# A change to a kernel

A Trainium2 kernel in Tile. Each change is traced through the code before it is run; then its result is given, and at the end why.

## The inputs

From the reference program:

~~~python
kernel_name = 'mk_perceiver_d2_seqx_r2_9aad09'
~~~

The reference program's inputs, by name, type and shape:

~~~text
x: float32 [16, 64, 512]
ctx_512: float32 [16, 1601, 256]
L0_xattn_Wq: float32 [512, 512]
L0_xattn_bq: float32 [512]
L0_xattn_Wk: float32 [256, 512]
L0_xattn_bk: float32 [512]
L0_xattn_Wv: float32 [256, 512]
L0_xattn_bv: float32 [512]
L0_xattn_Wo: float32 [512, 512]
L0_xattn_bo: float32 [512]
L0_attn_W_logA: float32 [16, 1, 32]
L0_attn_b_logA: float32 [16, 1]
L0_attn_W_XBC: float32 [16, 160, 32]
L0_attn_b_XBC: float32 [16, 160]
L0_attn_W_gate: float32 [16, 32, 32]
L0_attn_b_gate: float32 [16, 32]
L0_attn_W_out: float32 [512, 512]
L0_attn_b_out: float32 [512]
L0_ffn_router_w: float32 [16, 512]
L0_ffn_router_b: float32 [16]
L0_ffn_w1: float32 [2048, 512]
L0_ffn_b1: float32 [2048]
L0_ffn_w2: float32 [512, 2048]
L0_ffn_b2: float32 [512]
L1_xattn_Wq: float32 [512, 512]
L1_xattn_bq: float32 [512]
L1_xattn_Wk: float32 [256, 512]
L1_xattn_bk: float32 [512]
L1_xattn_Wv: float32 [256, 512]
L1_xattn_bv: float32 [512]
L1_attn_Wq: float32 [512, 64]
L1_attn_Wk: float32 [512, 64]
L1_attn_Wv: float32 [512, 512]
L1_ffn_w_gate: float32 [1536, 512]
L1_ffn_w_up: float32 [1536, 512]
L1_ffn_w_down: float32 [512, 1536]
~~~

## The kernel

This version passes the check below. Parts that the changes do not touch are left out, as marked.

~~~python
import math
from contextlib import ExitStack
import concourse.bass as bass
import concourse.tile as tile
from concourse import mybir
from concourse._compat import with_exitstack
from concourse.masks import make_identity
F32 = mybir.dt.float32
AF = mybir.ActivationFunctionType
ALU = mybir.AluOpType
AX = mybir.AxisListType
PSUM = bass.MemoryType.PSUM
P = 128
B, LQ, D = 16, 64, 512
NT = B * LQ
G = NT // P
LK, CD = 1601, 256
KC = (LK + P - 1) // P
FULL = (KC - 1) * P
KQ = ((0, 401), (401, 400), (801, 400), (1201, 400))
KB = ((0, 512), (512, 512), (1024, 512), (1536, 65))
NBLK, TOPK = 16, 4
FI = 1536
FC = FI // P
LN_EPS = 1e-5
NEG = -1.0e30
NORM0 = {18: (0,), 19: (1,), 20: (2,), 21: (3,), 27: (4,), 28: (5,)}
NPREP = 31
RND = 12582912.0
QMAX = 32767.0
C_BQ0, C_BK0, C_BB, C_BC, C_BG, C_B1, C_BQ1, C_BK1, NCOL = 0, 4, 8, 16, 24, 28, 44, 48, 52
R_BV0, R_BO0, R_BX, R_BOUT, R_B2, R_BV1, R_BA, R_RB, NROW = (
    0, 512, 1024, 1536, 2048, 2560, 3072, 3088, 3104)
def nkeys(c):
    return min(P, LK - c * P)
@with_exitstack
def perceiver_kernel(ctx: ExitStack, tc: tile.TileContext, x_d, ctxT_d, ctx_d, cols_d, rows_d,
# ... lines 38 to 41 left out
    def pool(stack, name, bufs=1, side="left", **kw):
        return stack.enter_context(
            tc.tile_pool(name=name, bufs=bufs, side=side, reuse_waits="tile", **kw))
    def mm(out, lhsT, rhs, start=True, stop=True):
        pe.matmul(out, lhsT=lhsT, rhs=rhs, start=start, stop=stop)
    turn = [0]
    def evac(out, in_):
        turn[0] += 1
        if turn[0] % 2:
            v.tensor_copy(out, in_)
        else:
            s.copy(out, in_)
    const = pool(ctx, "const")
    small = pool(ctx, "small", bufs=4)
    x = const.tile([P, G, D], F32, name="x", tag="x")
    cols = const.tile([P, NCOL], F32, name="cols", tag="cols")
    nc.sync.dma_start(out=cols, in_=cols_d)
    ident = const.tile([P, P], F32, name="ident", tag="ident")
    make_identity(nc, ident)
    eps = const.tile([P, 1], F32, name="eps", tag="eps")
    gp.memset(eps, LN_EPS)
    def col(at, n=1):
        return cols[:, at:at + n]
# ... lines 65 to 67 left out
    def load_w(name, src):
        n = src.shape[1]
        t = wpool.tile([P, n], F32, name=name, tag="w", padded_shape=[P, 2080])
        nc.sync.dma_start(out=t, in_=src)
        return t
    wkv0 = wpool.tile([P, 2048], F32, name="wkv0", tag="w", padded_shape=[P, 2080])
    nc.sync.dma_start(out=wkv0[:, :1024], in_=wkv0_d[:, :1024])
    rows = rpool.tile([P, NROW], F32, name="rows", tag="rows")
    def row(at, n=D):
        return rows[:, at:at + n]
    xnT = const.tile([P, 4, NT], F32, name="xnT", tag="xnT")
    lnp = pool(ctx, "lnp", bufs=2)
    st = const.tile([P, G, 6], F32, name="st", tag="st")
    mv = const.tile([P, G, 2], F32, name="mv", tag="mv")
    rstd = const.tile([P, G], F32, name="rstd", tag="rstd")
    def free(ins):
        return ins
    def ln_stats(g, pin=free):
        pin(v.bn_stats(st[:, g, :], x[:, g, :]))
        pin(v.bn_aggr(mv[:, g, :], st[:, g, :]))
    def ln_scale(g0, g1, pin=free):
        pin(s.activation(rstd[:, g0:g1], mv[:, g0:g1, 1], AF.Sqrt, bias=eps))
        pin(v.reciprocal(rstd[:, g0:g1], rstd[:, g0:g1]))
    def ln_norm(g, pin=free, xn=None):
        if xn is None:
            xn = lnp.tile([P, D], F32, name="xn", tag="xn")
        pin(v.tensor_scalar(xn, x[:, g, :], mv[:, g, 0:1], rstd[:, g:g + 1],
                            ALU.subtract, ALU.mult))
        return xn
    def ln_transpose(g, xn, ps_pool, pin=free, dst=None, seen=None):
        ps = ps_pool.tile([P, 4, P], F32, name="ps", tag="mm")
        for c in range(4):
            pin(pe.transpose(ps[:, c, :], xn[:, c * P:(c + 1) * P], ident))
        dst = xnT if dst is None else dst
        pin(s.copy(dst[:, :, g * P:(g + 1) * P], ps))
        if seen is not None:
            seen(g, ps)
    def ln_out(g, ps_pool, **kw):
        ln_transpose(g, ln_norm(g), ps_pool, **kw)
    def add_rows(bias, g0=0, g1=G):
        for g in range(g0, g1):
            gp.tensor_tensor(x[:, g, :], x[:, g, :], bias, ALU.add)
    dram = pool(ctx, "dram", space=bass.MemoryType.DRAM)
    grid = [dram.tile([P, 512], F32, name=f"grid{n}", tag=f"grid{n}") for n in range(3 * FC)]
# ... lines 112 to 116 left out
    def piece_load(n, prep):
        w = prep.tile([P, 16, 32], F32, name="w", tag="wraw")
        raw[n] = (w, prep.tile([P, 16], F32, name="wsc", tag="wsc"),
                  prep.tile([P, 16], F32, name="winv", tag="winv"))
        nc.sync.dma_start(out=w, in_=pieces[n].rearrange("p (b i) -> p b i", b=16))
    def piece_scale(n, pin=free):
        w, sc, inv = raw[n]
        pin(v.tensor_reduce(sc, w, AX.X, ALU.max, apply_absolute_value=True))
        pin(v.tensor_scalar(sc, sc, 1.0 / 7.0, 1e-12, ALU.mult, ALU.max))
        pin(v.reciprocal(inv, sc))
        pin(gp.tensor_tensor(w, w, inv.unsqueeze(2).to_broadcast([P, 16, 32]), ALU.mult))
    def piece_round(n, pin=free):
        w = raw[n][0]
        pin(v.tensor_scalar(w, w, RND, RND, ALU.add, ALU.subtract))
    def piece_store(n, pin=free):
        w, sc, inv = raw.pop(n)
        pin(gp.tensor_tensor(w, w, sc.unsqueeze(2).to_broadcast([P, 16, 32]), ALU.mult))
        nc.sync.dma_start(out=grid[n], in_=w.rearrange("p b i -> p (b i)"))
    with ExitStack() as st1:
# ... lines 136 to 139 left out
        def load_ctx(b):
            ctxT[b] = ctxp.tile([P, 2, LK], F32, name="ctxT", tag="ctxT")
            nc.sync.dma_start(out=ctxT[b], in_=ctxT_d[b].rearrange("(c p) k -> p c k", p=P))
        ones = qop.tile([P, P], F32, name="ones", tag="ones")
# ... lines 144 to 147 left out
        pin = tc.keep_in_program_order
        def pmm(out, lhsT, rhs, start=True, stop=True):
            pin(pe.matmul(out, lhsT=lhsT, rhs=rhs, start=start, stop=stop))
        kts, vts, sts, first, rms, nms, accs, avs = {}, {}, {}, {}, {}, {}, {}, {}
        def k_proj(u, i, z):
            b, c = u // 2, 2 * (u % 2) + i
            o, n = KQ[z]
            if z == 0:
                kts[u, i] = ktp.tile([P, LK], F32, name="kt", tag="kt")
            ps = ps_mm.tile([P, 512], F32, name="ps", tag="mm")
            for d in range(2):
                pmm(ps[:, :n], wkv0[:, 0, d, c * P:(c + 1) * P], ctxT[b][:, d, o:o + n],
                    d == 0, d == 1)
            pin(s.activation(kts[u, i][:, o:o + n], ps[:, :n], AF.Identity, bias=col(C_BK0 + c)))
        def v_proj(u, k):
            n = nkeys(k)
            b, e = u // 2, 256 * (u % 2)
            t = vts[u, k] = vp.tile([P, 256], F32, name="vt", tag="vt")
            ps = ps_mm.tile([P, 256], F32, name="ps", tag="mm")
            for i in range(2):
                pmm(ps[:n, :], ctxT[b][:, i, k * P:k * P + n], wkv0[:, 1, i, e:e + 256],
                    i == 0, i == 1)
            pin(v.tensor_tensor(t[:n, :], ps[:n, :], row(R_BV0 + e, 256)[:n, :], ALU.add))
        def flat(u):
            return sts[u]
        def by_head(t):
            return t.rearrange("p (r i j q) -> p r j i q", r=2, i=2, j=2)
        def scores(u, g):
            ks = range(4 * g, 4 * g + 4)
            last = KC - 1
            if g == 0:
                sts[u] = stp.tile([P, KC, 512], F32, name="st", tag="st")
            st = sts[u]
            sc = [ps_sc.tile([P, 4, 2 * P], F32, name="sc", tag=f"sc{r}") for r in range(2)]
            def one_chunk(out, k):
                n = nkeys(k)
                for i in range(2):
                    for r in range(2):
                        rows_ = slice(64 * r, 64 * r + 64)
                        pmm(out[r][:n, i * P:(i + 1) * P],
                            kts[u, i][rows_, k * P:k * P + n], qds[u % 2][rows_, i, :])
            for k in ks:
                one_chunk([sc[r][:, k - ks[0], :] for r in range(2)], k)
            if last == ks[-1] + 1:
                tail = [ps_mx.tile([P, 2 * P], F32, name="scl", tag="mx"),
                        ps_mm.tile([P, 2 * P], F32, name="scl", tag="mm")]
                one_chunk(tail, last)
            def keep(r):
                pin(s.copy(st[:, ks[0]:ks[-1] + 1, r * 256:(r + 1) * 256], sc[r]))
# ... lines 197 to 212 left out
        def diagonal(u):
            b, c = u // 2, 2 * (u % 2)
            for j in range(4):
                r = slice(32 * j, 32 * j + 32)
                pin(gp.tensor_copy(qds[u % 2][r, :, (j % 2) * LQ:(j % 2 + 1) * LQ],
                                   qo[r, c:c + 2, b * LQ:(b + 1) * LQ]))
        def first_max(u, r):
            if r == 0:
                rms[u] = mxp.tile([P, 2, 512], F32, name="rm", tag="rm")
            half = slice(r * 256, (r + 1) * 256)
            pin(v.tensor_tensor(rms[u][:, :, half], sts[u][:, 0:2, half], first[u][r][:, 2:4, :],
                                ALU.max))
        def last_max(u):
            k = KC - 1
            m = nkeys(k)
            pin(v.tensor_tensor(rms[u][:m, 0], rms[u][:m, 0], sts[u][:m, k, :], ALU.max))
            pin(v.tensor_tensor(rms[u][:, 0], rms[u][:, 0], rms[u][:, 1], ALU.max))
        def maxima(u):
            ps = ps_mx.tile([P, 4, P], F32, name="mt", tag="mx")
            for j in range(4):
                pin(pe.transpose(ps[:, j, :], rms[u][:, 0, j * P:(j + 1) * P], ident))
            nms[u] = mxp.tile([P, 4], F32, name="nm", tag="nm", bufs=2)
            pin(v.tensor_reduce(nms[u], ps, AX.X, ALU.max, negate=True))
        def shift(u):
            nb = ps_mx.tile([P, 4, P], F32, name="nb", tag="mx")
            for j in range(4):
                pin(pe.transpose(nb[:, j, :], nms[u][:, j:j + 1].to_broadcast([P, P]), ident))
            nb = nb.rearrange("p j e -> p (j e)")
            f = flat(u)
            for k in range(0, KC, 2):
                n = min(2, KC - k)
                m = nkeys(k + n - 1)
                pin(v.tensor_tensor(f[:m, k:k + n, :], f[:m, k:k + n, :],
                                    nb[:m].unsqueeze(1).to_broadcast([m, n, 512]), ALU.add))
        def exps(u, k):
# ... lines 248 to 253 left out
            if k == 2:
                accs[u] = mxp.tile([P, 2, 512], F32, name="acc", tag="acc")
                pin(gp.tensor_tensor(accs[u], f[:, 0:2, :], f[:, 2:4, :], ALU.add))
            elif 2 < k and n == 2:
                pin(gp.tensor_tensor(accs[u], accs[u], f[:, k:k + 2, :], ALU.add))
            elif n == 1:
                pin(gp.tensor_tensor(accs[u][:m, 0], accs[u][:m, 0], f[:m, k, :], ALU.add))
        def attend(u, i):
            st = sts[u]
            if i == 0:
                avs[u] = ps_av.tile([P, 2, 2, LQ], F32, name="av", tag="av")
            for k in range(KC):
                n = nkeys(k)
                for j in range(4):
                    e = (4 * i + j) * 32
                    pmm(avs[u][32 * j:32 * j + 32, 0, i, :], vts[u, k][:n, e:e + 32],
                        by_head(st[:n, k, :])[:, j // 2, j % 2, i, :], k == 0, k == KC - 1)
        def attend_chunk(u, k):
            st = sts[u]
            n = nkeys(k)
            if k == 0:
                t = ps_sc.tile([P, 2, 512], F32, name="av", tag="sc0")
                avs[u] = [t[:, 0, 0:LQ], t[:, 1, 0:LQ],
                          ps_sc.tile([P, 2, LQ], F32, name="av", tag="sc1")]
            for i in range(2):
                for j in range(4):
                    e = (4 * i + j) * 32
                    pmm(avs[u][i][32 * j:32 * j + 32, :], vts[u, k][:n, e:e + 32],
                        by_head(st[:n, k, :])[:, j // 2, j % 2, i, :], k == 0, k == KC - 1)
            for j in range(4):
                pmm(avs[u][2][32 * j:32 * j + 32, :, :], ones[:n, 0:32],
                    by_head(st[:n, k, :])[:, j // 2, j % 2, :, :], k == 0, k == KC - 1)
        def sum_up(u, t):
            for j in range(4):
                pmm(avs[u][32 * j:32 * j + 32, 1, :, :], ones[:, 0:32],
                    by_head(t)[:, j // 2, j % 2, :, :])
        def divide(u):
            b, hf = u // 2, u % 2
            rs = mxp.tile([P, 2, LQ], F32, name="rs", tag="rs")
            pin(v.reciprocal(rs, avs[u][:, 1]))
            pin(v.tensor_tensor(qo[:, 2 * hf:2 * hf + 2, b * LQ:(b + 1) * LQ], avs[u][:, 0], rs,
                                ALU.mult))
        def project(g, *between):
            po = ps_mm.tile([P, 512], F32, name="ps", tag="mm")
            for i in range(4):
                pmm(po, qo[:, i, g * P:(g + 1) * P], wo0[:, i, :], i == 0, i == 3)
                if i < len(between):
                    between[i]()
            pin(v.tensor_tensor(x[:, g, :], x[:, g, :], po, ALU.add))
        U = 2 * B
        ctxT[0] = ctxp.tile([P, 2, LK], F32, name="ctxT", tag="ctxT")
        for z, (o, n) in enumerate(KQ):
            nc.sync.dma_start(out=ctxT[0][:, :, o:o + n], in_=ctxT_d[0, :, o:o + n].rearrange(
                "(c p) k -> p c k", p=P))
# ... lines 308 to 318 left out
        with ExitStack() as stq:
            xtp = pool(stq, "xtp0")
            psq = pool(stq, "psq0", bufs=4, space=PSUM)
            xn0 = xtp.tile([P, 4, NT], F32, name="xn0", tag="xn0")
# ... lines 323 to 325 left out
            for g in range(G):
                ln_out(g, psq, dst=xn0)
            for h in range(2):
                for e in range(4):
                    ps = psq.tile([P, 512], F32, name="ps", tag="mm")
# ... lines 331 to 333 left out
                    v.tensor_scalar(qo[:, e, h * 512:(h + 1) * 512], ps, col(C_BQ0 + e),
                                    1.0 / math.sqrt(32), ALU.add, ALU.mult)
        wo0 = wpool.tile([P, 4, D], F32, name="wo0", tag="w", padded_shape=[P, 4, 520])
        for m in range(4):
# ... lines 338 to 346 left out
        qds = [mxp.tile([P, 2, P], F32, name="qd", tag=f"qd{i}") for i in range(2)]
# ... lines 348 to 352 left out
        for u in range(U + 1):
            old, new = u >= 1, u < U
            k_at = iter(range(0, KC, 2))
            def next_exps(n):
                for _ in range(n if old else 0):
                    exps(u - 1, next(k_at))
            def next_k(i, z):
                if old and new:
                    k_proj(u, i, z)
            def next_v(*ks):
                for k in ks:
                    v_proj(u, k)
# ... lines 365 to 368 left out
            if u < G:
                pin(gp.tensor_tensor(x[:, u, :], x[:, u, :], row(R_BO0), ALU.add))
            normed = [(g, ln_norm(g, pin)) for g in NORM0.get(u, ())]
            next_k(0, 0)
            if old and new:
                maxima(u - 1)
            next_k(0, 1)
            if not new:
                project(G - 2, lambda: maxima(u - 1), lambda: shift(u - 1))
                divide(u - 2)
                for k in range(0, KC, 2):
# ... lines 380 to 383 left out
                rs = mxp.tile([P, 2, LQ], F32, name="rs", tag="rs")
                pin(v.reciprocal(rs, avs[u - 1][2]))
                for i in range(2):
                    pin(v.tensor_tensor(qo[:, 2 * hf + i, b * LQ:(b + 1) * LQ], avs[u - 1][i],
                                        rs[:, i], ALU.mult))
                break
            if old:
# ... lines 391 to 394 left out
            for g, xn in normed:
                ln_transpose(g, xn, ps_mm, pin)
            next_k(0, 3)
            for z in range(4):
                next_k(1, z)
                next_exps((1, 1, 0, 2)[z])
            if old and u <= NPREP:
                piece_round(u - 1, pin)
            next_v(0, 1)
# ... lines 404 to 410 left out
            g = (u - 2) // 4
            if u >= 2 and (u - 2) % 4 == 3 and g < G - 2:
                project(g)
                ln_stats(g, pin)
                if g in (3, 5):
                    ln_scale(0 if g == 3 else 4, g + 1, pin)
            scores(u, 1)
            if old:
# ... lines 419 to 423 left out
            if u < NPREP:
                piece_scale(u, pin)
            if old and u <= NPREP:
                piece_store(u - 1, pin)
            scores(u, 2)
# ... lines 429 to 433 left out
            next_v(12)
            if u % 2 and u // 2 + 2 < B:
                load_ctx(u // 2 + 2)
        ln_stats(G - 2)
# ... lines 438 to 444 left out
    w1 = w1p.tile([P, 4, 2048], F32, name="w1", tag="w1")
    nc.sync.dma_start(out=w1, in_=w1_d.rearrange("p (c f) -> p c f", c=4))
    rw = w1p.tile([P, 4, NBLK], F32, name="rw", tag="rw")
    nc.sync.dma_start(out=rw, in_=rw_d.rearrange("p (c f) -> p c f", c=4))
    before = w1p.tile([P, NBLK, NBLK], F32, name="before", tag="before")
# ... lines 450 to 452 left out
    rwz = w1p.tile([P, 4, 32], F32, name="rwz", tag="rwz")
    gp.memset(rwz, 0.0)
    gp.tensor_copy(rwz[:, :, :NBLK], rw)
    four = w1p.tile([P, 32], F32, name="four", tag="four")
    v.tensor_reduce(four, ident.rearrange("p (c i) -> p i c", c=4), AX.X, ALU.add)
    with ExitStack() as st2:
        big = pool(st2, "big2")
        upto = big.tile([P, LQ], F32, name="upto", tag="upto")
        later = big.tile([P, P], F32, name="later", tag="later")
        gp.memset(upto, 1.0)
        gp.memset(later, 1.0)
        for at in (0, 64):
# ... lines 465 to 469 left out
        wXA = big.tile([P, 4, 132], F32, name="wXA", tag="wXA")
        nc.sync.dma_start(out=wXA[:, :, 0:128],
                          in_=wm_d[:, 0:512].rearrange("p (c e) -> p c e", c=4))
        nc.sync.dma_start(out=wXA[:, :, 128:132],
                          in_=wm_d[:, 2048:2064].rearrange("p (c e) -> p c e", c=4))
        wB = wm[:, 512:1024].rearrange("p (c e) -> p c e", c=4)
        wC = wm[:, 1024:1536].rearrange("p (c e) -> p c e", c=4)
        wG = wm[:, 1536:2048].rearrange("p (c e) -> p c e", c=4)
        gT = big.tile([P, 4, NT], F32, name="gT", tag="gT")
        X = big.tile([P, G, D], F32, name="X", tag="X")
        la = big.tile([P, G, 16], F32, name="la", tag="la")
        bcp = pool(st2, "bcp")
        tmp = pool(st2, "tmp2", bufs=2)
        ps2 = pool(st2, "ps2", bufs=2, space=PSUM)
        pw2 = pool(st2, "pw2", bufs=3, space=PSUM)
        def wide(name):
            return pw2.tile([P, 2, 512], F32, name=name, tag="wide")
        def make_x(g):
            t = slice(g * P, (g + 1) * P)
            ps = wide("pxa")
            for c in range(4):
                mm(ps[:, c // 2, (c % 2) * 132:(c % 2) * 132 + 132], xnT[:, c, t], wXA[:, c, :])
            pv = ps[:, :, 0:264].rearrange("p h (c e) -> p h c e", c=2)
            xb = tmp.tile([P, D], F32, name="xb", tag="xb")
            v.tensor_tensor(xb.rearrange("p (h c e) -> p h c e", h=2, c=2), pv[:, :, :, 0:128],
                            row(R_BX).rearrange("p (h c e) -> p h c e", h=2, c=2), ALU.add)
            s.activation(X[:, g, :], xb, AF.Silu)
            v.tensor_tensor(la[:, g, :].rearrange("p (h c e) -> p h c e", h=2, c=2),
                            pv[:, :, :, 128:132],
                            row(R_BA, 16).rearrange("p (h c e) -> p h c e", h=2, c=2), ALU.add)
        def make_gate(h):
            t = slice(h * 512, (h + 1) * 512)
            for c in range(4):
                ps = ps2.tile([P, 512], F32, name="ps", tag="mm")
                mm(ps, wG[:, c, :], xnT[:, c, t])
                v.tensor_scalar(gT[:, c, t], ps, col(C_BG + c), None, ALU.add)
        bcs = {}
        def make_bc(h):
            BT = bcp.tile([P, 8, 512], F32, name="BT", tag="BT")
            CT = bcp.tile([P, 8, 512], F32, name="CT", tag="CT")
            bcs[h] = BT, CT
            t = slice(h * 512, (h + 1) * 512)
            for c in range(4):
                for t_, w_, b_ in ((BT, wB, C_BB), (CT, wC, C_BC)):
                    ps = wide("pbc")
                    for r in range(2):
                        k = slice(64 * r, 64 * r + 64)
                        mm(ps[:, r, :], w_[k, c, :], xnT[k, c, t])
                    for r in range(2):
                        pair = 2 * c + r
                        pin(s.activation(t_[:, pair, :], ps[:, r, :], AF.Silu,
                                         bias=col(b_ + pair)))
        shape = [P, 2, 8, LQ]
        upto4 = upto.unsqueeze(1).unsqueeze(1).to_broadcast(shape)
        def decay(g):
            lah = la[:, g, :].rearrange("p (m r) -> p r m", r=2).unsqueeze(3).to_broadcast(shape)
            rt = tmp.tile(shape, F32, name="rt", tag="rt")
            gp.tensor_tensor(rt, upto4, lah, ALU.mult)
            pd = wide("pd")
            for r in range(2):
                mm(pd[:, r, :], later, rt[:, r].rearrange("p m i -> p (m i)"))
            return pd
        def mixing(g, pd):
            BT, CT = bcs[g // 4]
            pg = wide("pg")
            for m in range(8):
                for r in range(2):
                    k = slice(64 * r, 64 * r + 64)
                    for b in range(2):
                        at = (g % 4) * P + 64 * b
                        mm(pg[64 * b:64 * b + 64, r, m * LQ:(m + 1) * LQ],
                           BT[k, m, at:at + LQ], CT[k, m, at:at + LQ])
            ea = tmp.tile(shape, F32, name="ea", tag="ea")
            s.activation(ea.rearrange("p r m i -> p r (m i)"), pd, AF.Exp)
            mt = tmp.tile(shape, F32, name="mt", tag="mt")
            v.tensor_tensor(mt, pg.rearrange("p r (m i) -> p r m i", m=8), upto4, ALU.mult)
            v.tensor_tensor(mt, mt, ea, ALU.mult)
            return mt
        def gated(g, mt):
            py = wide("py")
            pv = py[:, :, 0:256].rearrange("p b (c i) -> p b c i", c=4)
            for c in range(4):
                for b in range(2):
                    k = slice(64 * b, 64 * b + 64)
                    for j in range(4):
                        head = 4 * c + j
                        mm(pv[32 * j:32 * j + 32, b, c, :], X[k, g, head * 32:head * 32 + 32],
                           mt[k, head % 2, head // 2, :])
            gv = gT[:, :, g * P:(g + 1) * P].rearrange("p c (b i) -> p b c i", b=2)
            v.tensor_tensor(gv, gv, pv, ALU.mult)
        def mixed(g):
            po = ps2.tile([P, 512], F32, name="ps", tag="mm")
            for c in range(4):
                mm(po, gT[:, c, g * P:(g + 1) * P], wout[:, c, :], c == 0, c == 3)
            v.tensor_tensor(x[:, g, :], x[:, g, :], po, ALU.add)
            if g != G - 2:
                ln_stats(g)
        for g in range(4):
            make_x(g)
        make_gate(0)
        make_bc(0)
        ln_out(G - 2, ps2)
        ln_out(G - 1, ps2)
        add_rows(row(R_BOUT))
        for g in range(4, G):
            make_x(g)
        make_gate(1)
        mt, xn = None, None
        for g in range(G):
            if g == 4:
                make_bc(1)
            pd = decay(g)
            if g == 1:
                new = mixing(g, pd)
            if g:
                gated(g - 1, mt)
            if g >= 2:
                ln_scale(g - 2, g - 1, pin)
                xn = ln_norm(g - 2)
            mt = new if g == 1 else mixing(g, pd)
            if g:
                mixed(g - 1)
            if g >= 2:
                ln_transpose(g - 2, xn, ps2)
        gated(G - 1, mt)
        ln_stats(G - 2)
        mixed(G - 1)
        ln_scale(G - 2, G - 1)
        ln_out(G - 2, ps2)
        ln_scale(G - 1, G)
    cT, cN, ctxt, ctxn = {}, {}, {}, {}
    def load_T(g):
        for b in (2 * g, 2 * g + 1) if g < G else ():
            cT[b] = ctxt[g % 2].tile([P, 2, LK], F32, name="cT", tag="cT")
            pin(nc.sync.dma_start(out=cT[b], in_=ctxT_d[b].rearrange("(c p) k -> p c k", p=P)))
    def load_N(g):
        for b in (2 * g, 2 * g + 1) if g < G else ():
            cN[b] = ctxn[g % 2].tile([P, KC, CD], F32, name="cN", tag="cN")
            pin(nc.sync.dma_start(out=cN[b][:, :KC - 1, :],
                                  in_=ctx_d[b, :FULL].rearrange("(p k) c -> p k c", k=KC - 1)))
            pin(nc.sync.dma_start(out=cN[b][:LK - FULL, KC - 1, :], in_=ctx_d[b, FULL:]))
    with ExitStack() as st3:
        big = pool(st3, "big3")
        w2, hT = [], []
        for i in range(4):
            w2.append(big.tile([P, 4, D], F32, name="w2", tag=f"w2{i}"))
            hT.append(big.tile([P, 4, 512], F32, name="hT", tag=f"hT{i}"))
# ... lines 617 to 620 left out
        bias = const.tile([P, 3], F32, name="bias", tag="bias")
        sums = const.tile([P, G + 1], F32, name="sums", tag="sums")
        wb = row(R_BV0)
        kept = dram.tile([NBLK, NT], F32, name="kept", tag="kept")
        st3a = st3.enter_context(ExitStack())
        mkp = pool(st3a, "mkp", bufs=3)
        masks = {}
        tmp = pool(st3a, "tmp3", bufs=2)
        psr = pool(st3, "psr", bufs=2, space=PSUM)
        ps3 = pool(st3, "ps3", bufs=6, space=PSUM)
        prep = pool(st3a, "prep", bufs=2)
        todo = list(range(NPREP, 3 * FC))
        lg = tmp.tile([P, G, NBLK], F32, name="lg", tag="lg", bufs=1)
        def route(q):
            pr = psr.tile([P, 512], F32, name="pr", tag="pr")
            for c in range(4):
                mm(pr[32 * c:32 * c + 32, :], rwz[:, c, :], xnT[:, c, q * 512:(q + 1) * 512])
            lp = tmp.tile([P, 512], F32, name="lp", tag="xn")
            s.copy(lp, pr)
            pr = psr.tile([P, 4, NBLK], F32, name="pl", tag="pr")
            for k in range(4):
                mm(pr[:, k, :], lp[:, k * P:(k + 1) * P], four[:, :NBLK])
            v.tensor_tensor(lg[:, 4 * q:4 * q + 4, :], pr,
                            row(R_RB, NBLK).unsqueeze(1).to_broadcast([P, 4, NBLK]), ALU.add)
            l4 = lg[:, 4 * q:4 * q + 4, :]
            shape = [P, 4, NBLK, NBLK]
            li = l4.unsqueeze(3).to_broadcast(shape)
            lj = l4.unsqueeze(2).to_broadcast(shape)
            gt = tmp.tile(shape, F32, name="gt", tag="gt", bufs=1)
            eq = tmp.tile(shape, F32, name="eq", tag="eq", bufs=1)
            v.tensor_tensor(gt, lj, li, ALU.is_gt)
            v.tensor_tensor(eq, lj, li, ALU.is_equal)
            v.tensor_tensor(eq, eq, before.unsqueeze(1).to_broadcast(shape), ALU.mult)
            v.tensor_tensor(gt, gt, eq, ALU.add)
            rank = tmp.tile([P, 4, NBLK], F32, name="rank", tag="rank", bufs=1)
            v.tensor_reduce(rank, gt, AX.X, ALU.add)
            v.tensor_scalar(rank, rank, TOPK - 0.5, None, ALU.is_lt)
            pr = psr.tile([NBLK, 4, P], F32, name="pt", tag="pr")
            for i in range(4):
                pe.transpose(pr[:, i, :], rank[:, i, :], ident)
            keepT = tmp.tile([NBLK, 512], F32, name="keepT", tag="keepT", bufs=1)
            s.copy(keepT, pr.rearrange("p a b -> p (a b)"))
            nc.sync.dma_start(out=kept[:, q * 512:(q + 1) * 512],
                              in_=keepT)
        def load_mask(n):
            q, i = divmod(n, NBLK)
            if q < 2:
                masks[n] = mkp.tile([P, 2, 512], F32, name="mk", tag="mk")
                nc.sync.dma_start(
                    out=masks[n],
                    in_=kept[i:i + 2, q * 512:(q + 1) * 512].partition_broadcast(P))
        wkT = wkv1[:, 0:1024].rearrange("p (c e) -> p c e", c=4)
        wv1 = wkv1[:, 1024:2048].rearrange("p (c e) -> p c e", c=2)
        W = wq1[:, :, 0:CD]
        def fold_weights():
            wqT = [tmp.tile([P, 2, D], F32, name="wqT", tag=n, bufs=1) for n in ("gt", "eq")]
            def part(e):
                return wqT[e // 2][:, e % 2, :]
            for e in range(4):
                ps = ps3.tile([P, 4, P], F32, name="ps", tag="mm")
                for c in range(4):
                    pe.transpose(ps[:, c, :], wq1[:, c, e * P:(e + 1) * P], ident)
                evac(part(e), ps.rearrange("p c d -> p (c d)"))
            ps = ps3.tile([P, D], F32, name="ps", tag="mm")
# ... lines 685 to 688 left out
            for h in range(2):
                ps = ps3.tile([P, 2, CD], F32, name="ps", tag="mm")
# ... lines 691 to 696 left out
        def bias_part(i):
            if i == 0:
                pbs.append(ps3.tile([P, 3], F32, name="pb", tag="mm"))
            for e in range(4):
                mm(pbs[0][:, i:i + 1],
                   wkT[:, e, i * P:(i + 1) * P] if i < 2
                   else col(C_BK1 + e).to_broadcast([P, P]), col(C_BQ1 + e), e == 0, e == 3)
            if i == 2:
                v.tensor_copy(bias, pbs[0])
        pbs = []
        route(0)
        for n in range(0, 6, 2):
            load_mask(n)
        def bias_product(g, pin=free):
            xw = lnp.tile([P, D], F32, name="xw", tag="xn")
            gp.tensor_tensor(xw, x[:, g, :], wb, ALU.mult)
            pin(v.tensor_reduce(sums[:, g:g + 1], xw, AX.X, ALU.add))
        for q in range(2):
            t = slice(q * 512, (q + 1) * 512)
            for i in range(NBLK):
                ps = ps3.tile([P, 512], F32, name="ps", tag="mm")
                for c in range(4):
                    mm(ps, w1[:, c, i * P:(i + 1) * P], xnT[:, c, t], c == 0, c == 3)
                h = hT[i // 4][:, i % 4, :]
                s.activation(h, ps, AF.Relu, bias=col(C_B1 + i))
                v.tensor_tensor(h, h, masks[16 * q + i - i % 2][:, i % 2, :],
                                ALU.mult)
                if i % 2:
                    load_mask(16 * q + i + 5)
                if q and i % 2 == 0 and 2 <= i < 10:
                    ln_out(i // 2 - 1, ps3)
                if q and i % 2 and 2 <= i < 8:
                    bias_part(i // 2 - 1)
                if not q and i == 1:
                    ln_out(G - 1, ps3)
                    add_rows(row(R_B2))
                if not q and i == 3:
                    route(1)
                if not q and 2 <= i < 2 + len(todo):
                    piece_load(todo[i - 2], prep)
                if not q and 3 <= i < 3 + len(todo):
                    piece_scale(todo[i - 3])
                if not q and 4 <= i < 4 + len(todo):
                    piece_round(todo[i - 4])
                    piece_store(todo[i - 4])
# ... lines 742 to 748 left out
            def down(i, k, po):
                mm(po, hT[i // 4][:, i % 4, k * P:(k + 1) * P], w2[i // 4][:, i % 4, :],
                   i == 0, i == NBLK - 1)
            if q == 0:
                for k in range(4):
                    po = ps3.tile([P, 512], F32, name="ps", tag="mm")
# ... lines 755 to 758 left out
            else:
                pos = [ps3.tile([P, 512], F32, name="ps", tag="mm") for k in range(4)]
# ... lines 761 to 771 left out
    with ExitStack() as st4:
# ... lines 773 to 777 left out
        qtT = qp.tile([P, 2, NT], F32, name="qtT", tag="qtT")
        qbk = qp.tile([P, G], F32, name="qbk", tag="qbk")
        def folded_q(h):
            t = slice(h * 512, (h + 1) * 512)
            for c2 in range(2):
                ps = ps_mm.tile([P, 512], F32, name="ps", tag="mm")
                for c in range(4):
                    pmm(ps, W[:, c, c2 * P:(c2 + 1) * P], xnT[:, c, t], c == 0, c == 3)
                s.activation(qtT[:, c2, t], ps, AF.Identity, bias=bias[:, c2:c2 + 1])
        ep4 = pool(st4, "ep4", bufs=2)
# ... lines 788 to 792 left out
        def q_bk(h):
            t = slice(4 * h, 4 * h + 4)
            v.tensor_scalar(qbk[:, t], mv[:, t, 0], sums[:, G:], None, ALU.mult)
            v.tensor_tensor(qbk[:, t], sums[:, t], qbk[:, t], ALU.subtract)
            v.tensor_tensor(qbk[:, t], qbk[:, t], rstd[:, t], ALU.mult)
            v.tensor_scalar(qbk[:, t], qbk[:, t], bias[:, 2:3], None, ALU.add)
        def scores4(g, turns={}, xns=None):
            sc = ps_sc.tile([P, 4 * 512], F32, name="sc", tag="sc")
            for i, (o, n) in enumerate(KB):
                for c in range(2):
                    for r in range(2):
                        b = 2 * g + r
                        pmm(sc[64 * r:64 * r + 64, o:o + n], qtT[:, c, b * LQ:(b + 1) * LQ],
                            cT[b][:, c, o:o + n], c == 0, c == 1)
                for k in turns.get(i, ()):
                    ln_transpose(k, xns[k - 4], ps_mm, pin)
            top = small.tile([P, 1], F32, name="top", tag="top")
            pin(v.tensor_reduce(top, sc[:, :LK], AX.X, ALU.max))
            sh = small.tile([P, 1], F32, name="sh", tag="sh")
            pin(v.tensor_tensor(top, top, qbk[:, g:g + 1], ALU.add))
            pin(v.tensor_tensor(sh, qbk[:, g:g + 1], top, ALU.subtract))
            es4[g] = ep4.tile([P, LK], F32, name="es", tag="es")
            sm4[g] = small.tile([P, 2], F32, name="sm", tag="sm")
# ... lines 816 to 820 left out
        def transpose4(g):
            at = at4[g] = atp4.tile([P, KC, P], F32, name="at", tag="at")
            for k0 in range(0, KC, 4):
                ks = range(k0, min(k0 + 4, KC))
                ps = ps_mm.tile([P, 4, P], F32, name="ps", tag="mm")
                for k in ks:
                    n = nkeys(k)
                    pin(pe.transpose(ps[:n, k - k0, :], es4[g][:, k * P:k * P + n], ident))
                n = nkeys(ks[-1]) if len(ks) == 1 else P
                s.copy(at[:n, k0:k0 + len(ks), :], ps[:n, :len(ks), :])
        def attend4(g):
            u = ps_av.tile([P, CD], F32, name="u", tag="u")
            for k in range(KC):
                n = nkeys(k)
                for r in range(2):
                    pmm(u[64 * r:64 * r + 64, :], at4[g][:n, k, 64 * r:64 * r + 64],
                        cN[2 * g + r][:n, k, :], k == 0, k == KC - 1)
            rs = small.tile([P, 1], F32, name="rs1", tag="rs1")
            v.tensor_tensor(rs, sm4[g][:, 0:1], sm4[g][:, 1:2], ALU.add)
            v.reciprocal(rs, rs)
            us4[g] = ep4.tile([P, CD], F32, name="us", tag="us", bufs=1)
            v.tensor_scalar(us4[g], u, rs, None, ALU.mult)
        def turn4(g):
            ps = ps_mm.tile([P, 2, P], F32, name="ps", tag="mm")
            for c in range(2):
                pin(pe.transpose(ps[:, c, :], us4[g][:, c * P:(c + 1) * P], ident))
            us4[g] = ep4.tile([P, 2, P], F32, name="uT", tag="uT", bufs=1)
            s.copy(us4[g], ps)
        def output4(g):
            po = ps_mm.tile([P, 512], F32, name="ps", tag="mm")
            for c in range(2):
                pmm(po, us4[g][:, c, :], wv1[:, c, :], c == 0, c == 1)
            v.tensor_tensor(x[:, g, :], x[:, g, :], po, ALU.add)
            ln_stats(g)
# ... lines 855 to 857 left out
        xns = atp4.tile([P, KC, P], F32, name="at", tag="at").rearrange("p k r -> p (k r)")
        xns = [ln_norm(4), ln_norm(5),
               *(ln_norm(6 + k, xn=xns[:, k * D:(k + 1) * D]) for k in range(2))]
        scores4(0, {1: (4, 5), 2: (6, 7)}, xns)
        load_T(2)
        folded_q(1)
# ... lines 864 to 868 left out
        for g in range(G):
# ... lines 870 to 881 left out
            if g >= 4:
                ln_out(g - 4, ps_mm, pin=pin)
        ln_scale(4, 7)
        turn4(G - 1)
        output4(G - 1)
        for g in (4, 5, 6):
            ln_out(g, ps_mm, pin=pin)
        ln_scale(G - 1, G)
    early.close()
    mx = const.tile([P, 5, 24], F32, name="mx", tag="mx")
    def absmax(i, k, in_):
        axis = AX.XY if len(in_.shape) == 3 else AX.X
        v.tensor_reduce(mx[:, i, k:k + 1], in_, axis, ALU.max, apply_absolute_value=True)
    wug = pool(ctx, "wug", side="right", bufs=2)
    wst = pool(ctx, "wst", side="right", bufs=4)
    wgT = wug.tile([P, 4, FI], F32, name="wgT", tag="wf")
    wuT = wug.tile([P, 4, FI], F32, name="wuT", tag="wf")
    def transposed_grid(n, dst, ps_pool, evac=evac):
        w = wst.tile([P, 512], F32, name="w", tag="wraw")
        nc.sync.dma_start(out=w, in_=grid[n])
        ps = ps_pool.tile([P, 4, P], F32, name="psw", tag="psw")
        for c in range(4):
            pe.transpose(ps[:, c, :], w[:, c * P:(c + 1) * P], ident)
        evac(dst, ps)
    with ExitStack() as st5:
        big = pool(st5, "big5")
        wqk = big.tile([P, 4, P], F32, name="wqk", tag="wqk")
        nc.sync.dma_start(out=wqk, in_=wqk_d.rearrange("p (c e) -> p c e", c=4))
        wv2 = big.tile([P, 4, D], F32, name="wv2", tag="wv2")
        nc.sync.dma_start(out=wv2, in_=wv2_d.rearrange("p (c e) -> p c e", c=4))
        mask5 = big.tile([P, P], F32, name="mask5", tag="mask5")
# ... lines 913 to 916 left out
        QT = big.tile([64, NT], F32, name="QT", tag="QT")
        KT = big.tile([64, NT], F32, name="KT", tag="KT")
        V = big.tile([P, G, D], F32, name="V", tag="V")
# ... lines 920 to 922 left out
        jobs = [(i * FC + f, dst[:, :, f * P:(f + 1) * P])
                for i, dst in enumerate((wgT, wuT)) for f in range(FC)]
        def next_jobs(n):
            for _ in range(n):
                transposed_grid(*jobs.pop(0), psw)
        eT5, rs5 = {}, {}
        def scores5(h):
            t = slice(h * 512, (h + 1) * 512)
            ps = ps5.tile([P, 512], F32, name="ps", tag="mm")
            for c in range(4):
                mm(ps, wqk[:, c, :], xnT[:, c, t], c == 0, c == 3)
            v.tensor_copy(QT[:, t], ps[0:64, :])
            s.copy(KT[:, t], ps[64:128, :])
            sc = ps5.tile([P, 4, P], F32, name="sc", tag="mm")
# ... lines 937 to 939 left out
            sm = tmp.tile([P, 4, P], F32, name="sm5", tag="sm5")
            v.tensor_tensor(sm, sc, mask5.unsqueeze(1).to_broadcast([P, 4, P]), ALU.add)
            nm = small.tile([P, 4], F32, name="nm5", tag="nm5")
            v.tensor_reduce(nm, sm, AX.X, ALU.max, negate=True)
            v.tensor_scalar(nm, nm, 0.125, None, ALU.mult)
            den = small.tile([P, 4], F32, name="den", tag="den")
            for k in range(4):
                s.activation(sm[:, k, :], sm[:, k, :], AF.Exp, bias=nm[:, k:k + 1], scale=0.125,
                             accum_out=den[:, k:k + 1])
            rs5[h] = small.tile([P, 4], F32, name="rs5", tag="rs5")
            v.reciprocal(rs5[h], den)
            return sm
        def turn5(h, sm):
            ps = ps5.tile([P, 4, P], F32, name="ps", tag="mm")
            for k in range(4):
                pe.transpose(ps[:, k, :], sm[:, k, :], ident)
            eT5[h] = tmp.tile([P, 4, P], F32, name="eT", tag="eT")
            evac(eT5[h], ps)
        def values5(*gs):
            for g in gs:
                ps = ps5.tile([P, 512], F32, name="ps", tag="mm")
                for c in range(4):
                    mm(ps, xnT[:, c, g * P:(g + 1) * P], wv2[:, c, :], c == 0, c == 3)
                evac(V[:, g, :], ps)
                next_jobs(2)
        def attend5(*gs):
            for g in gs:
                h, k = divmod(g, 4)
                po = ps5.tile([P, 512], F32, name="ps", tag="mm")
                mm(po, eT5[h][:, k, :], V[:, g, :])
                v.scalar_tensor_tensor(x[:, g, :], po, rs5[h][:, k:k + 1], x[:, g, :], ALU.mult,
                                       ALU.add)
                ln_stats(g)
        def norm6(g, ps_pool):
            ln_out(g, ps_pool, seen=lambda g, ps: absmax(0, g, ps))
        sm = scores5(0)
        values5(0, 1)
# ... lines 977 to 998 left out
    with ExitStack() as st6:
        big = pool(st6, "big6")
        gate = big.tile([P, FC, NT], F32, name="gate", tag="gate")
        up = big.tile([P, FC, NT], F32, name="up", tag="up")
        rnd = big.tile([P, 1], F32, name="rnd", tag="rnd")
        neg = big.tile([P, 1], F32, name="neg", tag="neg")
# ... lines 1005 to 1008 left out
        def grid_of(i, n, unit=None):
            m = small.tile([P, 1], F32, name="qm", tag="qm")
            v.tensor_reduce(m, mx[:, i, :n], AX.X, ALU.max)
            pm = psc.tile([P, P], F32, name="pm", tag="pm")
            pe.transpose(pm, m.to_broadcast([P, P]), ident)
            a = small.tile([P, 1], F32, name="qa", tag="qa")
            v.tensor_reduce(a, pm, AX.X, ALU.max)
            st = small.tile([P, 1], F32, name="qs", tag=f"qs{i}", bufs=1)
            inv = small.tile([P, 1], F32, name="qi", tag=f"qi{i}", bufs=1)
# ... lines 1018 to 1024 left out
        with ExitStack() as sta:
# ... lines 1026 to 1037 left out
            def products(i, w_, dst, f):
                for h in range(2):
                    ps = ps6.tile([P, 512], F32, name="ps", tag="mm")
                    for c in range(4):
                        mm(ps, w_[:, c, f * P:(f + 1) * P],
                           xnT[:, c, h * 512:(h + 1) * 512], c == 0, c == 3)
                    s.copy(dst[:, f, h * 512:(h + 1) * 512], ps)
                    absmax(i, 2 * f + h, ps)
            def silu(f):
                gt = gate[:, f, :]
                s.activation(gt, gt, AF.Identity, bias=rnd, scale=ig)
                v.tensor_scalar(gt, gt, RND, None, ALU.subtract)
                sm = tmp.tile([P, NT], F32, name="sm", tag="sm")
                s.activation(sm, gt, AF.Sigmoid, scale=sg)
                v.tensor_scalar(sm, sm, 65535.0 / 65536.0, RND / 65536.0, ALU.min, ALU.add)
                v.scalar_tensor_tensor(gt, sm, RND / 65536.0, gt, ALU.subtract, ALU.mult)
                absmax(3, f, gt)
            def down_weights(f, ps_pool, evac):
                o, k = divmod(f, 3)
                transposed_grid(2 * FC + f, wdT[:, 4 * k:4 * k + 4, o * P:(o + 1) * P], ps_pool,
                                evac)
# ... lines 1059 to 1061 left out
            wdT = wug.tile([P, FC, D], F32, name="wdT", tag="wf")
# ... lines 1063 to 1074 left out
            both = small.tile([P, 1], F32, name="both", tag="both")
# ... lines 1076 to 1092 left out
        def result(g, po):
            ot = tmp.tile([P, D], F32, name="ot", tag="ot")
            v.scalar_tensor_tensor(ot, po, so, x[:, g, :], ALU.mult, ALU.add)
            nc.sync.dma_start(out=out_d[g * P:(g + 1) * P, :], in_=ot)
        pos = [pd6.tile([P, D], F32, name="po", tag="po") for _ in range(G - 1)]
# ... lines 1098 to 1103 left out
        last = psc.tile([P, D], F32, name="po", tag="pm")
# ... lines 1105 to 1109 left out
def _layouts(a):
    import numpy as np
    def rows_p(w):
        n = w.shape[0] // P
        return w.reshape(n, P, -1).transpose(1, 0, 2).reshape(P, -1)
    def cols_p(b):
        return b.reshape(-1, P).T
    def pairs_p(b):
        return b.reshape(8, P).T
    W = a["L0_attn_W_XBC"]
    bX = a["L0_attn_b_XBC"]
    def block_diagonal(w, width):
        out = np.zeros((4, 32, 4, width), w.dtype)
        o = w.shape[1]
        for j in range(4):
            at = (j * o) % width
            out[j, :, :, at:at + o] = w[j::4].transpose(2, 0, 1)
        return out.reshape(P, 4 * width)
# ... lines 1128 to 1162 left out
def kernel(**inputs):
# ... lines 1164 to 1170 left out
    for name, a in _layouts({k: _np.asarray(t) for k, t in inputs.items()}).items():
        arrays[f"in_{name}_dram"] = a
        args.append(nc.dram_tensor(f"in_{name}_dram", a.shape, _mybir.dt.from_np(a.dtype),
                                   kind="ExternalInput").ap())
    args.append(nc.dram_tensor("out_0_dram", (NT, D), F32, kind="ExternalOutput").ap())
# ... lines 1176 to 1180 left out
~~~

## The check

Each version is built for the chip and then run in the instruction-level simulator with its race detector on. The run must end, and the outputs must be finite and agree with the reference within bounds. A version can fail by a data race, a semaphore race, a deadlock, NaN or inf, wrong values, a read of memory that it has not written, or a refusal by the build. The simulator fills memory that was never written with NaN and refuses most reads of bytes that still belong to an earlier tile. Tile gives a tile its slot at its first write; tiles of one tag take their slots in the order in which the code first writes them, while other ready work may be reordered; a deadlock over slots is found when the kernel is built.

## Change 1, to the kernel above

~~~diff
--- before.py
+++ after.py
@@ -484,7 +484,7 @@
         pw2 = pool(st2, "pw2", bufs=3, space=PSUM)
         def wide(name):
             return pw2.tile([P, 2, 512], F32, name=name, tag="wide")
-        def make_x(g):
+        def make_x(g, mm=mm, pin=free):
             t = slice(g * P, (g + 1) * P)
             ps = wide("pxa")
             for c in range(4):
@@ -493,7 +493,7 @@
             xb = tmp.tile([P, D], F32, name="xb", tag="xb")
             v.tensor_tensor(xb.rearrange("p (h c e) -> p h c e", h=2, c=2), pv[:, :, :, 0:128],
                             row(R_BX).rearrange("p (h c e) -> p h c e", h=2, c=2), ALU.add)
-            s.activation(X[:, g, :], xb, AF.Silu)
+            pin(s.activation(X[:, g, :], xb, AF.Silu))
             v.tensor_tensor(la[:, g, :].rearrange("p (h c e) -> p h c e", h=2, c=2),
                             pv[:, :, :, 128:132],
                             row(R_BA, 16).rearrange("p (h c e) -> p h c e", h=2, c=2), ALU.add)
@@ -504,24 +504,26 @@
                 mm(ps, wG[:, c, :], xnT[:, c, t])
                 v.tensor_scalar(gT[:, c, t], ps, col(C_BG + c), None, ALU.add)
         bcs = {}
-        def make_bc(h):
+        def make_bc(h, *between):
             BT = bcp.tile([P, 8, 512], F32, name="BT", tag="BT")
             CT = bcp.tile([P, 8, 512], F32, name="CT", tag="CT")
             bcs[h] = BT, CT
             t = slice(h * 512, (h + 1) * 512)
             for c in range(4):
-                for t_, w_, b_ in ((BT, wB, C_BB), (CT, wC, C_BC)):
+                for i, (t_, w_, b_) in enumerate(((BT, wB, C_BB), (CT, wC, C_BC))):
                     ps = wide("pbc")
                     for r in range(2):
                         k = slice(64 * r, 64 * r + 64)
-                        mm(ps[:, r, :], w_[k, c, :], xnT[k, c, t])
+                        pmm(ps[:, r, :], w_[k, c, :], xnT[k, c, t])
                     for r in range(2):
                         pair = 2 * c + r
                         pin(s.activation(t_[:, pair, :], ps[:, r, :], AF.Silu,
                                          bias=col(b_ + pair)))
+                    if 2 * c + i < len(between):
+                        between[2 * c + i]()
         shape = [P, 2, 8, LQ]
         upto4 = upto.unsqueeze(1).unsqueeze(1).to_broadcast(shape)
-        def decay(g):
+        def decay(g, mm=mm):
             lah = la[:, g, :].rearrange("p (m r) -> p r m", r=2).unsqueeze(3).to_broadcast(shape)
             rt = tmp.tile(shape, F32, name="rt", tag="rt")
             gp.tensor_tensor(rt, upto4, lah, ALU.mult)
@@ -545,7 +547,7 @@
             v.tensor_tensor(mt, pg.rearrange("p r (m i) -> p r m i", m=8), upto4, ALU.mult)
             v.tensor_tensor(mt, mt, ea, ALU.mult)
             return mt
-        def gated(g, mt):
+        def gated(g, mt, mm=mm):
             py = wide("py")
             pv = py[:, :, 0:256].rearrange("p b (c i) -> p b c i", c=4)
             for c in range(4):
@@ -557,7 +559,7 @@
                            mt[k, head % 2, head // 2, :])
             gv = gT[:, :, g * P:(g + 1) * P].rearrange("p c (b i) -> p b c i", b=2)
             v.tensor_tensor(gv, gv, pv, ALU.mult)
-        def mixed(g):
+        def mixed(g, mm=mm):
             po = ps2.tile([P, 512], F32, name="ps", tag="mm")
             for c in range(4):
                 mm(po, gT[:, c, g * P:(g + 1) * P], wout[:, c, :], c == 0, c == 3)
@@ -567,27 +569,32 @@
         for g in range(4):
             make_x(g)
         make_gate(0)
-        make_bc(0)
-        ln_out(G - 2, ps2)
-        ln_out(G - 1, ps2)
+        xns = [ln_norm(g) for g in (G - 2, G - 1)]
+        make_bc(0, lambda: None,
+                lambda: ln_transpose(G - 2, xns[0], ps2, pin),
+                lambda: ln_transpose(G - 1, xns[1], ps2, pin),
+                *(lambda g=g: make_x(g, pmm, pin) for g in range(4, G)))
         add_rows(row(R_BOUT))
-        for g in range(4, G):
-            make_x(g)
         make_gate(1)
         mt, xn = None, None
         for g in range(G):
             if g == 4:
-                make_bc(1)
-            pd = decay(g)
+                pds = []
+                make_bc(1, lambda: None, lambda: gated(g - 1, mt, pmm), lambda: None,
+                        lambda: mixed(g - 1, pmm), lambda: None,
+                        lambda: pds.append(decay(g, pmm)))
+                pd = pds[0]
+            else:
+                pd = decay(g)
             if g == 1:
                 new = mixing(g, pd)
-            if g:
+            if g and g != 4:
                 gated(g - 1, mt)
             if g >= 2:
                 ln_scale(g - 2, g - 1, pin)
                 xn = ln_norm(g - 2)
             mt = new if g == 1 else mixing(g, pd)
-            if g:
+            if g and g != 4:
                 mixed(g - 1)
             if g >= 2:
                 ln_transpose(g - 2, xn, ps2)
@@ -631,12 +638,13 @@
         prep = pool(st3a, "prep", bufs=2)
         todo = list(range(NPREP, 3 * FC))
         lg = tmp.tile([P, G, NBLK], F32, name="lg", tag="lg", bufs=1)
-        def route(q):
+        def route(q, mm=mm, pin=free):
             pr = psr.tile([P, 512], F32, name="pr", tag="pr")
             for c in range(4):
                 mm(pr[32 * c:32 * c + 32, :], rwz[:, c, :], xnT[:, c, q * 512:(q + 1) * 512])
             lp = tmp.tile([P, 512], F32, name="lp", tag="xn")
             s.copy(lp, pr)
+            yield
             pr = psr.tile([P, 4, NBLK], F32, name="pl", tag="pr")
             for k in range(4):
                 mm(pr[:, k, :], lp[:, k * P:(k + 1) * P], four[:, :NBLK])
@@ -655,9 +663,10 @@
             rank = tmp.tile([P, 4, NBLK], F32, name="rank", tag="rank", bufs=1)
             v.tensor_reduce(rank, gt, AX.X, ALU.add)
             v.tensor_scalar(rank, rank, TOPK - 0.5, None, ALU.is_lt)
+            yield
             pr = psr.tile([NBLK, 4, P], F32, name="pt", tag="pr")
             for i in range(4):
-                pe.transpose(pr[:, i, :], rank[:, i, :], ident)
+                pin(pe.transpose(pr[:, i, :], rank[:, i, :], ident))
             keepT = tmp.tile([NBLK, 512], F32, name="keepT", tag="keepT", bufs=1)
             s.copy(keepT, pr.rearrange("p a b -> p (a b)"))
             nc.sync.dma_start(out=kept[:, q * 512:(q + 1) * 512],
@@ -704,9 +713,14 @@
             if i == 2:
                 v.tensor_copy(bias, pbs[0])
         pbs = []
-        route(0)
-        for n in range(0, 6, 2):
-            load_mask(n)
+        PT = 6
+        first = route(0, pmm, pin)
+        next(first)
+        def masked(q, i):
+            h = hT[i // 4][:, i % 4, :]
+            v.tensor_tensor(h, h, masks[16 * q + i - i % 2][:, i % 2, :], ALU.mult)
+            if i % 2:
+                load_mask(16 * q + i + 5)
         def bias_product(g, pin=free):
             xw = lnp.tile([P, D], F32, name="xw", tag="xn")
             gp.tensor_tensor(xw, x[:, g, :], wb, ALU.mult)
@@ -716,13 +730,20 @@
             for i in range(NBLK):
                 ps = ps3.tile([P, 512], F32, name="ps", tag="mm")
                 for c in range(4):
-                    mm(ps, w1[:, c, i * P:(i + 1) * P], xnT[:, c, t], c == 0, c == 3)
+                    (mm if q or i > PT else pmm)(ps, w1[:, c, i * P:(i + 1) * P], xnT[:, c, t],
+                                                 c == 0, c == 3)
                 h = hT[i // 4][:, i % 4, :]
                 s.activation(h, ps, AF.Relu, bias=col(C_B1 + i))
-                v.tensor_tensor(h, h, masks[16 * q + i - i % 2][:, i % 2, :],
-                                ALU.mult)
-                if i % 2:
-                    load_mask(16 * q + i + 5)
+                if q or i > PT:
+                    masked(q, i)
+                elif i == PT:
+                    next(first, None)
+                    for n in range(0, 6, 2):
+                        load_mask(n)
+                    for k in range(PT + 1):
+                        masked(q, k)
+                elif i == 1:
+                    next(first)
                 if q and i % 2 == 0 and 2 <= i < 10:
                     ln_out(i // 2 - 1, ps3)
                 if q and i % 2 and 2 <= i < 8:
@@ -731,7 +752,8 @@
                     ln_out(G - 1, ps3)
                     add_rows(row(R_B2))
                 if not q and i == 3:
-                    route(1)
+                    for _ in route(1):
+                        pass
                 if not q and 2 <= i < 2 + len(todo):
                     piece_load(todo[i - 2], prep)
                 if not q and 3 <= i < 3 + len(todo):
~~~

### Trace

1. The hunks, in the diff's order:
 - `make_x` takes `mm` and `pin`. Its SiLU may be pinned; it uses tag `wide` (3 slots of 2 banks), `xb`, `X`, `la`.
 - `make_bc` takes callbacks, issues its matmuls through `pmm`, and runs a callback, while any is left, after each of its 8 `pbc` tiles.
 - `decay`, `gated` and `mixed` take `mm`.
 - The phase-2 driver runs the transposes of groups 6 and 7 and `make_x(4..7)` inside `make_bc(0)`, and `gated(3)`, `mixed(3)` and `decay(4)` inside `make_bc(1)`.
 - `route` becomes a generator with two yields. Tags: `pr` (PSUM, 2 slots), `xn` (2), `gt`, `eq`, `rank`, `keepT` (1 each).
 - `route(0)` is started before the loop. `masked` is new, with `PT = 6`.
 - The q=0 loop pins the matmuls for i ≤ 6, resumes `first` at i=1 and i=6, and delays the first seven mask multiplies.
 - `route(1)` is drained in one go at i=3.

2. Names. `pmm` and `pin` are bound in the same function during the first phase, so both exist here. `first` rebinds a dictionary whose printed users all belong to the first phase. The lambdas that capture `g` and `mt` run inside `make_bc` in the same trip, so they see g=4 and the `mt` of mixing 3. `lambda g=g` binds 4..7. The new `i` in `make_bc` is local. These resolve.

3. `make_bc(0, ...)`: are the transposes issued before their readers? Callback 1 transposes group 6, callback 2 group 7, and callbacks 3..6 run `make_x(4)` to `make_x(7)`. `make_x(6)` at callback 5 reads `xnT` columns 768..895, written at callback 1. The `pbc` matmuls read columns 0..511, which are disjoint. `wide` has three slots; each `pbc` is released after its two activations and each `pxa` after its two vector reads, and none of those waits on a later item. `make_gate(1)` still follows the transposes. No fault.

4. `make_bc(1, ...)` at g=4. `BT` and `CT` have one buffer each, so their first write waits for mixing(3)'s matmuls, which were issued in trip g=3 and depend only on half 0. Callback 1 runs `gated(3)`, whose `mt` was produced in trip 3. Callback 3 runs `mixed(3)`, reading `gT` after that product. Callback 5 makes `pd`, which holds one `wide` slot while tiles 6 and 7 of `pbc` use the other two. Then `mixing(4, pd)` takes `pg` and frees `pd` through Exp. `ln_scale(2, 3)` and the g=2 normalisation follow the `mixed(2)` of trip 3. This order closes without a cycle.

5. Masks in q=0. At i=6 the code loads masks 0, 2, 4 into three slots, then `masked(0,0)` and `masked(0,1)` use mask 0, after which `load_mask(6)` takes its slot. `masked(0,3)` loads 8, `masked(0,5)` loads 10, and `masked(0,6)` reads mask 6, already loaded. At i=7 the next load is 12. In each case the old mask's readers precede the load. The ReLU results 0..6 wait in distinct planes `hT[i // 4][:, i % 4, :]`. The mask order is sound, provided `kept` for half 0 is written by then.

6. The generator timeline, by hand.
 - Before the loop: `next(first)` writes `pr` tile 1 and `lp`, then yields.
 - i=1: the second `next(first)` writes `pr`-tag tile 2 (`pl`), then `lg`, `gt`, `eq`, and `rank` tile A through `v.tensor_reduce(rank, gt, AX.X, ALU.add)` and the compare. It yields before the transposes.
 - i=3: `for _ in route(1): pass` runs all of route 1: `pr`-tag tiles 3, 4 and 5 (`pr`, `pl`, `pt`), `rank` tile B, its transposes, `keepT` and the store.
 - i=6: `next(first, None)` resumes route 0 and writes `pr`-tag tile 6 (`pt`) by transposing `rank` A.

7. Does `rank` B have a slot at i=3? The line is `rank = tmp.tile([P, 4, NBLK], F32, name="rank", tag="rank", bufs=1)`. There is one slot. A's last readers are `pin(pe.transpose(pr[:, i, :], rank[:, i, :], ident))` for i=0..3, traced at i=6. A release depends on every accessor of the tile, so B's first write must wait for those four transposes.

8. Could the scheduler bring the i=6 transposes forward, ahead of B? They write `pr`-tag tile 6. Tiles of one tag get their first writes in code order, so tile 6 follows tile 5. Tile 5 is route 1's `pt`, first written by transposes that read `rank` B. The chain is:
 - B's reduce waits for the release of A;
 - A's release waits for route 0's transposes into tile 6;
 - tile 6 waits for tile 5 to be first written;
 - tile 5's transposes wait for B's reduce.
This is a cycle, and pinning is not needed to form it. The two `pr` slots do not help, since the order of first writes already binds; a second `pr` slot only concerns how many tiles live at once.

9. Did the earlier arrangement contain this overlap? There `route(0)` ran whole before the loop, so A was transposed before `route(1)` began. The split yield introduced it. The loop at i=3 is unconditional for q=0, and 1 < 3 < 6 places B between A's write and A's read in every build.

10. Other one-slot tags at that point: `gt` and `eq` of route 0 are last read before the second yield, so route 1 may reuse them. `keepT` is first written by route 1 and then by route 0, each consumed by its store, which would be fine by itself. `lg` is one tile with separate halves. Only `rank` is held across the yield.

11. Weighing: the phase-2 interleaving closes, and the mask order would hold if route 0 could finish. The `rank` cycle is certain on every schedule and is a slot deadlock, which the build detects before any value is computed. The forecast is a deadlock over the single `rank` slot.

Verdict before the run: it deadlocks (chance of passing: 4 in 100).

### Result

The version deadlocked.

~~~text
DeadlockException: Deadlock detected!
Tile rank_12603 (needed by I-12604, InstTensorReduce from kernel.py::664) is waiting for a slot of tag 'rank' (without tag= or offset=, a tile's tag is its name) of pool 'tmp3' (bufs=1); all of that tag's slots are held by rank_12549.
If the tiles on a line above must be live at the same time, raise bufs= for their tag or give some of them another tag.
  line 1198, in kernel: with _tile.TileContext(nc) as tc:
~~~

## Trying a fix

Steps 7 and 8 found it: rank_12603 in I-12604 is route 1's tile B, and rank_12549 is route 0's tile A, not yet transposed, in the one `rank` slot of tmp3. Starting `route(1)` after `first` ends supplies the release without a second slot.

~~~diff
--- before.py
+++ after.py
@@ -752,5 +752,5 @@
                     ln_out(G - 1, ps3)
                     add_rows(row(R_B2))
-                if not q and i == 3:
+                if not q and i == PT + 1:
                     for _ in route(1):
                         pass
~~~

At i=6 `first` reads `rank` A, so B at i=7 waits only for uses already traced, and the `pr` tiles run route 0, then route 1. Half 1 of `kept` is still written before `load_mask(16)` at i=11. No space is added. The risk is a second slot cycle among the pinned matmuls, or left-out lines near the loop that counted on route 1 at i=3; both look less likely than a pass. Chance of passing: 80 in 100.

The patched version passed the check.

The pass confirms that starting route 1 after `next(first, None)` cures the slot cycle; the patched version was not run on a chip. It gives up running route 1 between the parts of route 0, and starts it four trips later. `bufs=2` on `rank` would also break the cycle and keep i=3, for 256 more bytes per partition, but no run tested that or the change's other hunks alone.

## Why change 1 failed

Two of Tile's rules, as stated with the check and in the trace, decide the case: a tile's slot comes free only after every reader of the tile, and tiles of one tag are first written in code order. Before the change, `route(0)` ran whole before the loop, so its `rank` had been transposed before `route(1)` was called, and one slot was enough.

On a chip. The build stops while the instructions are being ordered, so no program exists and nothing reaches a chip.

The trace in hindsight. The forecast was right. Steps 6 to 8 decided it: the generator timeline, the single `rank` slot, and the closing edge through the `pr` tag, which shows why the scheduler cannot simply bring the transposes forward. The count of six `pr`-tag tiles recounts correctly: two of route 0, three of route 1, then route 0's last. The message does not print the `pr` edge, so that part rests on the code and Tile's ordering rule. The pass of the patched version supports steps 3 to 5 in the simulator, since it differs from the failing one only in where route 1 starts.

To carry over. When a routine is split into resumable parts, list each tile still to be read at every yield, and count the tiles of its tag that other code writes before the reading part is emitted. If they need more slots than the tag has, the version is safe only where the reading part can be scheduled ahead of them; follow its own waits, such as the write order of its output tag, to see whether one leads back to the tile that waits for the slot.
